# A change to a kernel

A Trainium2 kernel in raw Bass. Each change is traced through the code before it is run; then its result is given, and at the end why.

## The inputs

From the reference program:

~~~python
kernel_name = 'mk_prb_d1_jaxref_r8_1775c2'
~~~

The reference program's inputs, by name, type and shape:

~~~text
L0_attn_hidden_states: float32 [8, 256, 128]
L0_attn_Wq: float32 [128, 128]
L0_attn_Wf: float32 [128, 128]
L0_attn_Wi: float32 [128, 128]
L0_attn_g_weight: float32 [128]
L0_attn_Wo: float32 [128, 128]
L0_ffn_centroids: float32 [8, 128]
L0_ffn_Wp: float32 [128, 128]
L0_ffn_bp: float32 [128]
L0_ffn_W1: float32 [8, 128, 512]
L0_ffn_b1: float32 [8, 512]
L0_ffn_W2: float32 [8, 512, 128]
L0_ffn_b2: float32 [8, 128]
~~~

## The kernel

This version passes the check below. Parts that the changes do not touch are left out, as marked.

~~~python
from contextlib import ExitStack
import numpy as np
import concourse.bass as bass
from concourse import mybir
F32 = mybir.dt.float32
F32R = mybir.dt.float32r
BF16 = mybir.dt.bfloat16
I32 = mybir.dt.int32
U32 = mybir.dt.uint32
ALU = mybir.AluOpType
ACT = mybir.ActivationFunctionType
AX = mybir.AxisListType
P = 128
def gla_and_routed_experts(
    nc: bass.Bass,
    x_in: bass.AP,
    wq_in: bass.AP,
    wf_in: bass.AP,
    wi_in: bass.AP,
    gw_in: bass.AP,
    wo_in: bass.AP,
    cent_in: bass.AP,
# ... lines 23 to 29 left out
):
    BATCH, T, D = x_in.shape
    H = 8
    DK = D // H
    E, _, F = w1_in.shape
    N = BATCH * T
    NB = N // P
    GB = 2
    G = BATCH // GB
    GT = GB * T
    BPG = GT // P
    TOPK = 2
    PAIRS = TOPK * NB
    TILES = (N * TOPK + E * (P - 1)) // P
    FC = F // P
    BANK = 512
    TP = T + 2
    QUAD = 4
    QUADS = DK // QUAD
    STEPS = G * DK
    LN_EPS = RMS_EPS = 1e-5
    MAX_NORM, BALL_EPS, NORM_CAP = 0.95, 1e-7, 0.99
    ARG_MIN = float(np.float32(1.0) + np.float32(BALL_EPS))
    FAR = 1e30
    RSQRT_GUESS = float(0x5F3759DF)
    NEWTON = 3
    WARM = 8
    QSCALE = float(DK) ** -0.5
    ROWS_OUT = TOPK * N
    SH = P.bit_length() - 1
    assert D == P and GB == 2 and GT == BANK and F == BANK and TILES == 39 and DK * H == D and N & (N - 1) == 0
    STATES = 4
    PRODUCTS = 2 * QUAD
    SPREADS = 8
    LAG = 6
    XRS = 6
    XTS = 3
    W1S = 8
    HGS = 3
    YBS = 4
    PER_TILE = 2 * FC + 1
    UNITS_OF_STEPS, STEPS_OF_UNITS = 20, 3
    FIRST_STEP = 4
    UNITS = (TILES + 1) * PER_TILE
    SUMS_AT = (7, 9, 11, 13)
    VALUES_AT = (9, 11, 13, 15)
    DIAGONALS_FROM = 20
    DV_ROW = 576
    xn_dram = nc.dram_tensor("normalised_rows", (N, D), F32).ap()
    dv_dram = nc.dram_tensor("value_differences", (G, P, DV_ROW), F32).ap()
    ys_dram = nc.dram_tensor("expert_rows_out", (ROWS_OUT, D), F32).ap()
    with ExitStack() as ctx:
        def sb(name, shape, dt=F32):
            return ctx.enter_context(nc.sbuf_tensor(name, shape, dt))
        def sem(name):
            return ctx.enter_context(nc.semaphore(name))
        banks = ctx.enter_context(nc.psum_tensor("banks", [P, 8, BANK], F32))
        bank = [banks[:, i, :] for i in range(8)]
        differences = banks[:, 2:4, :].rearrange("p b t -> p (b t)")[:, BANK - TP:BANK + TP]
        turned_rows = [bank[i][:, 0:P] for i in range(2)]
        expert_out = [bank[2 + i][:, 0:P] for i in range(2)]
        first_out = [bank[6 + i] for i in range(2)]
        added, projected_out = bank[4], bank[5]
        norm2_ps = projected_out[:, 0:BPG]
        x_sb = sb("x_sb", [P, NB, D])
        acc = x_sb
        xn = sb("xn", [P, NB, D])
# ... lines 97 to 119 left out
        b2 = sb("b2", [P, E, D])
        warm = sb("warm", [P, 1])
        ident = sb("ident", [P, P])
        centre = sb("centre", [P, P])
        turn_q = sb("turn_q", [P, P])
        ones = sb("ones", [P, P])
        before = sb("before", [P, P])
        head_of = sb("head_of", [P, H])
        head_ones = sb("head_ones", [P, D])
        gather = sb("gather", [P, QUADS, QUAD * H])
# ... lines 130 to 136 left out
        q_t = sb("q_t", [P, G, GT])
        x_t = q_t
        gate = sb("gate", [P, BATCH, TP])
        v_t = sb("v_t", [P, G, GT])
        dv = [sb(f"dv{i}", [P, GB, TP]) for i in range(SPREADS)]
# ... lines 142 to 147 left out
        o_sq = sb("o_sq", [P, GT])
        att = sb("att", [P, G - 1, GT])
        rms = sb("rms", [P, 3, NB])
        cent = sb("cent", [E + 1, D])
        cp_bp = sb("cp_bp", [P, E + 1])
        cp_prod = sb("cp_prod", [P, 2 * E + 1])
        zz = sb("zz", [P, NB])
# ... lines 155 to 192 left out
        y_rows = sb("y_rows", [P, TOPK, NB, D])
# ... lines 194 to 196 left out
        weigh = xn[:].rearrange("p (k n) d -> p k n d", k=TOPK)
# ... lines 198 to 202 left out
        s_b2 = sem("s_b2")
        s_wo = sem("s_wo")
        s_w2 = sem("s_w2")
        s_const = sem("s_const")
# ... lines 207 to 226 left out
        s_proj = sem("s_proj")
        s_taken = sem("s_taken")
# ... lines 229 to 244 left out
        s_scan = sem("s_scan")
        s_qs = sem("s_qs")
        s_red = sem("s_red")
        s_qv = sem("s_qv")
        s_ot = sem("s_ot")
        s_osq = sem("s_osq")
        s_norm = sem("s_norm")
        s_att = sem("s_att")
        s_att_sb = sem("s_att_sb")
        s_mean = sem("s_mean")
        s_rms = sem("s_rms")
        s_acc = sem("s_acc")
        s_xs = [sem(f"s_xs{i}") for i in range(XRS)]
        s_b2f = sem("s_b2f")
        s_w1of = [sem(f"s_w1of{i}") for i in range(W1S)]
        s_primed = sem("s_primed")
        s_tr = sem("s_tr")
        s_xst = sem("s_xst")
        s_l1 = sem("s_l1")
        s_hg = sem("s_hg")
        s_l2 = sem("s_l2")
        s_yb = sem("s_yb")
# ... lines 267 to 269 left out
        s_fin = sem("s_fin")
# ... lines 271 to 276 left out
        def in_quads(a):
            return a.rearrange("p (c q h) -> p c q h", c=QUAD, h=H)
        def by_quad(a):
            return a.rearrange("p (h q c) -> p c q h", h=H, c=QUAD)
        def tiles_of(g):
            return slice(g * BPG, (g + 1) * BPG)
        def batches_of(g):
            return slice(g * GB, (g + 1) * GB)
        PROJ = [("d", 0, 2), ("f", 0, 4), ("d", 1, 2), ("f", 1, 5), ("d", 2, 2), ("f", 2, 6), ("d", 3, 2), ("f", 3, 4)]
        PROJ += [("q", g, (5, 6, 4, 5)[g]) for g in range(G)]
        PROJ += [("i", g, (6, 4, 5, 6)[g]) for g in range(G)]
        PROJ += [("s", g, 5) for g in range(G)]
        RC = E + 1
        bp = cp_bp[:, E:E + 1]
        Z_BANK, PER_BANK, Z_BANKS = 2, 3, 6
        def z_of(n):
            return banks[:, Z_BANK + n // PER_BANK, n % PER_BANK * (D + RC):(n % PER_BANK + 1) * (D + RC)]
        def route_columns(first, last):
            return banks[:, Z_BANK:Z_BANK + Z_BANKS - 1, 0:PER_BANK * (D + RC)].rearrange("p b (n c) -> p b n c", c=D + RC)[:, :, :, first:last]
        def channels(g):
            return xn_t[:, batches_of(g), 1:T + 1]
        def following(g):
            return xn_t[:, batches_of(g), 2:T + 2]
        def taken(kind, g):
            return 1 + [k for k, (a, b, _) in enumerate(PROJ) if (a, b) == (kind, g)][0]
        def last_in_bank(k):
            earlier = [m for m in range(k) if PROJ[m][2] == PROJ[k][2]]
            return 1 + earlier[-1] if earlier else 0
        def first_of(j):
            return j % QUAD * QUADS * H + j // QUAD * H
        def units_by(n):
            return min(max(n - FIRST_STEP + 1, 0) * UNITS_OF_STEPS // STEPS_OF_UNITS, UNITS)
        def slot_after(n):
            return -(-units_by(n) // PER_TILE)
        def second_layer_step(t):
            return [n for n in range(STEPS) if units_by(n) >= (t + 1) * PER_TILE + 2 * FC][0]
        def expert_registers(engine, name, first, last):
            regs = [engine.alloc_register(f"{name}_{t}") for t in range(first, last)]
            engine.load(regs, own[0:1, first:last])
            return [engine.snap(r, min_val=0, max_val=E - 1) for r in regs]
        EACH_LOAD = 8
        RSQRT_STEPS = 2 + 3 * NEWTON
        EARLY = G - 1
        LAST_GATHER_AT, ADD_AT, OUTPUT_AT, NORMS_AT, MEAN_AT = 1, 2, 3, 6, 8
        FINISH_EACH = 2
        BY_PE, LAST = (0, 1), (3, 2)
        made = {}
        block = ctx.enter_context(nc.Block())
        @block.gpsimd
        def _(pool):
            V = nc.gpsimd
            count = [0]
            def link(ins, name=None):
                count[0] += 1
                ins.then_inc(s_const, 1)
                pool.wait_ge(s_const, count[0])
                if name:
                    made[name] = count[0]
            link(V.memset(ones[:], 1.0), "ones")
            link(V.memset(ident[:], 0.0))
            link(V.affine_select(out=ident[:], in_=ident[:], compare_op=ALU.not_equal, fill=1.0,
                                 base=0, pattern=[[-1, P]], channel_multiplier=1), "ident")
            link(V.tensor_scalar(centre[:], ident[:], 1.0 / D, None, ALU.subtract), "centre")
            link(V.memset(xn_t[:, :, 0:1], 0.0))
            link(V.memset(xn_t[:, :, T + 1:T + 3], 0.0))
            link(V.memset(gate[:, :, 0:1], 0.0))
            link(V.memset(gate[:, :, T + 1:TP], 0.0), "edges")
# ... lines 344 to 370 left out
            def fetch_rows(t):
                if t >= XRS:
                    pool.wait_ge(s_tr, t - XRS + 1)
                V.indirect_dma_start(
                    out=xs[t % XRS][:], out_offset=None, in_=xn_dram,
                    in_offset=bass.IndirectOffsetOnAxis(ap=source[:, t:t + 1], axis=0)).then_inc(s_xs[t % XRS], 16)
# ... lines 377 to 379 left out
            def return_rows(t):
                pool.wait_ge(s_yb, t + 1)
                pool.reg_add(limit, last_row, 0)
                V.indirect_dma_start(
                    out=ys_dram, out_offset=bass.IndirectOffsetOnAxis(ap=place[:, t:t + 1], axis=0),
                    in_=yb[t % YBS], in_offset=None, bounds_check=pool.snap(limit, min_val=0, max_val=ROWS_OUT - 1),
                    oob_is_err=False).then_inc(s_ys[t % YBS], 16)
            def values(g):
                pool.wait_ge(s_taken, taken("s", g))
                V.tensor_tensor(q_v[:, g, :], q_sum[:, g, :], v_t[:, g, :], ALU.mult).then_inc(s_qv, 1)
# ... lines 390 to 419 left out
            def send_rows(g):
                sp.wait_ge(s_xn, g + 1)
                sp.dma_start(xn_rows[:, tiles_of(g), :], xn[:, tiles_of(g), :]).then_inc(s_xd, 16)
            def send_differences(g):
                sp.wait_ge(s_taken, taken("d", g))
                sp.dma_start(dv_dram[g, :, 0:GB * TP], dv_rows[g]).then_inc(s_dvs[g], 16)
            def load_differences(n):
                g, j = n // DK, n % DK
                if n % DK == 0:
                    sp.wait_ge(s_dvs[g], 16)
                if n >= SPREADS:
                    sp.wait_ge(s_scan, n - SPREADS + 1)
                sp.dma_start(dv[n % SPREADS][:].rearrange("p b t -> p (b t)"),
                             bass.AP(tensor=dv_dram.tensor, offset=(g * P + first_of(j)) * DV_ROW,
                                     ap=[[DV_ROW, H], [0, DK], [1, GB * TP]])).then_inc(s_dv[n % SPREADS], 16)
# ... lines 435 to 445 left out
            def load_w1(t, e):
                sp.dma_start(w1_of[t % W1S][:], w1_in[bass.ds(e, 1), :, :].rearrange("o d f -> (o d) f")).then_inc(s_w1of[t % W1S], 16)
# ... lines 448 to 471 left out
        def _(act):
            A = nc.scalar
# ... lines 474 to 478 left out
            def channel_raw(g):
                act.wait_ge(s_xr, g + 1)
                A.copy(x_t[:, g, :], bank[g % 2][:]).then_inc(s_xt, 1)
            def squares_of_projection(n):
                act.wait_ge(s_zp, n // PER_BANK + 1)
                A.activation(qstate[:, n // BPG, n % BPG * D:(n % BPG + 1) * D], z_of(n)[:, 0:D], ACT.Square, accum_out=zz[:, n:n + 1]).then_inc(s_zq, 1)
# ... lines 485 to 502 left out
            def normalise(g):
                for n in range(g * BPG, (g + 1) * BPG):
                    last = A.activation(xn[:, n, :], x_sb[:, n, :], ACT.Identity, bias=shift[:, n:n + 1], scale=rstd[:, n:n + 1])
                last.then_inc(s_xn, 1)
            def channel_major(g):
                act.wait_ge(s_xtp, g + 1)
                A.copy(channels(g), bank[g % 2][:].rearrange("p (b t) -> p b t", b=GB)).then_inc(s_xnt, 1)
            def take(kind, g):
                k = taken(kind, g) - 1
                b = PROJ[k][2]
                act.wait_ge(s_proj, k + 1)
                rows = bank[b][:].rearrange("p (b t) -> p b t", b=GB)
                if kind == "d":
                    A.copy(dv_rows[g], differences).then_inc(s_taken, 1)
                elif kind == "i":
                    A.copy(v_t[:, g, :], bank[b][:]).then_inc(s_taken, 1)
                elif kind == "f":
                    A.activation(gate[:, batches_of(g), 1:T + 1], rows, ACT.Sigmoid).then_inc(s_taken, 1)
                elif kind == "q":
                    A.activation(q_t[:, g, :], bank[b][:], ACT.Silu).then_inc(s_taken, 1)
                else:
                    A.copy(q_sum[:, g, :], bank[b][:]).then_inc(s_taken, 1)
# ... lines 525 to 539 left out
            take("f", 2)
            take("d", 3)
            take("f", 3)
            take("q", 0)
            take("q", 1)
            act.wait_ge(s_const, made["slots"])
            act.wait_ge(s_tile, 1)
            A.activation(told[:, 0:TILES, :], in_tile[:], ACT.Copy, scale=token_no[:, 0:1]).then_inc(s_told_a, 1)
            act.wait_ge(s_b1g, 1)
            A.copy(b1[:].rearrange("p e c -> p (e c)"), bank[1][:, 0:E * FC]).then_inc(s_b1, 1)
            A.copy(gwo_q[:], bank[1][:, P:P + D]).then_inc(s_gwo, 1)
            take("q", 2)
            take("q", 3)
            for g in range(G):
                take("i", g)
            def turned(t):
                act.wait_ge(s_tr, t + 1)
                if t >= XTS:
                    act.wait_ge(s_l1, t - XTS + 1)
                A.copy(xs_t[t % XTS][:], turned_rows[t % 2]).then_inc(s_xst, 1)
            def gelu(t, e):
                act.wait_ge(s_l1, t + 1)
                if t >= HGS:
                    act.wait_ge(s_l2, t - HGS + 1)
                for c in range(FC):
                    last = A.activation(hg[t % HGS][:, c * P:(c + 1) * P], first_out[t % 2][:, c * P:(c + 1) * P], ACT.Gelu,
                                        bias=b1[:, bass.ds(e, 1), c:c + 1].rearrange("p o c -> p (o c)"))
                last.then_inc(s_hg, 1)
            def bias(t, e):
                if t >= 2:
                    act.wait_ge(s_yb, t - 1)
                A.copy(expert_out[t % 2], b2[:, bass.ds(e, 1), :].rearrange("p o d -> p (o d)")).then_inc(s_b2f, 1)
            def expert_rows(t):
                act.wait_ge(s_l2, t + 1)
                if t >= YBS:
                    act.wait_ge(s_ys[t % YBS], 16 * (t // YBS))
                A.copy(yb[t % YBS], expert_out[t % 2]).then_inc(s_yb, 1)
            def squares(g):
                act.wait_ge(s_ot, g + 1)
                if g > 0:
                    act.wait_ge(s_norm, g)
                A.activation(o_sq[:], o_t[:], ACT.Square).then_inc(s_osq, 1)
            def attended(g):
                act.wait_ge(s_att, g + 1)
                A.copy(att[:, g, :], projected_out[:]).then_inc(s_att_sb, 1)
            def weights_on_diagonals(i):
                for k in range(TOPK):
                    A.activation(weigh[:, k, i, :], ident[:], ACT.Copy, scale=weight[:, k, i:i + 1]).then_inc(s_diag, 1)
            act.wait_ge(s_own, 1)
            act.wait_ge(s_b2, 16)
            owner = []
            def expert_of(t):
                if t == len(owner):
                    owner.extend(expert_registers(act, "b_of", t, min(t + EACH_LOAD, TILES)))
                return owner[t]
            act.wait_ge(s_primed, 1)
            bias(0, expert_of(0))
            bias(1, expert_of(1))
            turned(0)
            turned(1)
            for s in range(TILES + 1):
                for g in range(G):
                    if s == slot_after(SUMS_AT[g]):
                        take("s", g)
                for g in range(EARLY):
                    if s == slot_after((g + 1) * DK + LAST_GATHER_AT):
                        squares(g)
# ... lines 607 to 614 left out
                    gelu(s, expert_of(s))
                if s > 0:
                    expert_rows(s - 1)
                    if s + 1 < TILES:
                        bias(s + 1, expert_of(s + 1))
                if s + 2 < TILES:
                    turned(s + 2)
            for g in BY_PE:
                act.wait_ge(s_ysum, g + 1)
                A.copy(acc[:, tiles_of(g), :].rearrange("p n d -> p (n d)"), bank[g][:]).then_inc(s_fin, 1)
                act.wait_ge(s_fin, g + 1)
                act.dma_start(out_rows[:, tiles_of(g), :], acc[:, tiles_of(g), :]).then_inc(s_out_a, 16)
        @block.tensor
        def _(pe):
            M = nc.tensor
            pe.wait_ge(s_const, made["ones"])
            for _ in range(WARM):
                M.matmul(bank[6][:, 0:P], ones[:], ones[:], start=True, stop=True)
            pe.wait_ge(s_const, made["ident"])
            def turn_raw(g):
                pe.wait_ge(s_x[g], 16)
                if g >= 2:
                    pe.wait_ge(s_xt, g - 1)
                for j in range(BPG):
                    last = M.transpose(bank[g % 2][:, j * P:(j + 1) * P], x_sb[:, g * BPG + j, :], ident[:])
                last.then_inc(s_xr, 1)
            def routing_product(n):
                pe.wait_ge(s_xt, n // BPG + 1)
                ins = M.matmul(z_of(n), x_t[:, n // BPG, n % BPG * P:(n % BPG + 1) * P], wz[:], start=True, stop=True)
                if n % PER_BANK == PER_BANK - 1 or n == NB - 1:
                    ins.then_inc(s_zp, 1)
# ... lines 646 to 666 left out
            def turn_group(g):
                pe.wait_ge(s_xn, g + 1)
                pe.wait_ge(s_xt, G)
                if g >= 2:
                    pe.wait_ge(s_xnt, g - 1)
                for j in range(BPG):
                    last = M.transpose(bank[g % 2][:, j * P:(j + 1) * P], xn[:, g * BPG + j, :], ident[:])
                last.then_inc(s_xtp, 1)
            weights_of = {"i": wi_q, "f": wf, "q": wq}
            def project(kind, g):
                k = taken(kind, g) - 1
                b = PROJ[k][2]
                if last_in_bank(k):
                    pe.wait_ge(s_taken, last_in_bank(k))
                if kind == "d":
                    pe.wait_ge(s_xnt, g + 1)
                    for i in range(GB):
                        rows = xn_t[:, g * GB + i, :]
                        M.matmul(differences[:, i * TP:(i + 1) * TP], wi_q[:], rows[:, 0:TP], start=True, stop=False)
                        last = M.matmul(differences[:, i * TP:(i + 1) * TP], wi_neg[:], rows[:, 1:TP + 1], start=False, stop=True)
                    last.then_inc(s_proj, 1)
                elif kind == "s":
                    pe.wait_ge(s_taken, taken("q", g))
                    M.matmul(bank[b][:], head_ones[:], q_t[:, g, :], start=True, stop=True).then_inc(s_proj, 1)
                else:
                    M.matmul(bank[b][:], weights_of[kind][:], following(g) if kind == "i" else channels(g), start=True, stop=True).then_inc(s_proj, 1)
# ... lines 693 to 715 left out
            pe.wait_ge(s_b1in, 16)
            pe.wait_ge(s_const, made["gwo"])
            pe.wait_ge(s_xnt, G)
            M.transpose(bank[1][:, 0:E * FC], b1_rows[:], ident[0:E * FC, 0:E * FC])
            M.matmul(bank[1][:, P:P + D], turn_q[:], gwo[:], start=True, stop=True).then_inc(s_b1g, 1)
            def gather_quad(k):
                q = k % QUADS
                if q == 0 and k > 0:
                    pe.wait_ge(s_ot, k // QUADS)
                for c in range(QUAD):
                    n = k * QUAD + c
                    pe.wait_ge(s_qs, n + 1)
                    last = M.matmul(added[32 * c:32 * (c + 1), :], gather[:, q, :], qstate[:, n % PRODUCTS, :],
                                    start=(q == 0), stop=(q == QUADS - 1), tile_position=(0, 32 * c))
                last.then_inc(s_red, 1)
            def output(g):
                pe.wait_ge(s_ot, g + 1)
                if g == 0:
                    pe.wait_ge(s_taken, len(PROJ))
                else:
                    pe.wait_ge(s_att_sb, g)
                    pe.wait_ge(s_mean, g)
                for j in range(BPG):
                    last = M.matmul(projected_out[:, j * D:(j + 1) * D], o_t[:, j * P:(j + 1) * P], gwo_q[:], start=True, stop=True)
                last.then_inc(s_att, 1)
            def norms(g, ps):
                pe.wait_ge(s_osq, g + 1)
                for j in range(BPG):
                    last = M.matmul(ps[:, j:j + 1], o_sq[:, j * P:(j + 1) * P], ones[:, 0:1], start=True, stop=True)
                last.then_inc(s_norm, 1)
# ... lines 746 to 753 left out
            project("q", 3)
            for g in range(G):
                project("i", g)
            def expert_turn(t):
                if t >= 2:
                    pe.wait_ge(s_xst, t - 1)
                pe.wait_ge(s_xs[t % XRS], 16 * (t // XRS + 1))
                M.transpose(turned_rows[t % 2], xs[t % XRS][:], ident[:]).then_inc(s_tr, 1)
            def first_layer(t, c):
                if c == 0:
                    pe.wait_ge(s_w1of[t % W1S], 16 * (t // W1S + 1))
                    pe.wait_ge(s_xst, t + 1)
                    if t >= 2:
                        pe.wait_ge(s_hg, t - 1)
                ins = M.matmul(first_out[t % 2][:, c * P:(c + 1) * P], w1_of[t % W1S][:, c * P:(c + 1) * P],
                               xs_t[t % XTS][:], start=True, stop=True)
                if c == FC - 1:
                    ins.then_inc(s_l1, 1)
            def second_layer(t, e, c):
                if c == 0:
                    pe.wait_ge(s_hg, t + 1)
                    pe.wait_ge(s_b2f, t + 1)
                ins = M.matmul(expert_out[t % 2], hg[t % HGS][:, c * P:(c + 1) * P],
                               w2[:, bass.ds(e, 1), c * D:(c + 1) * D].rearrange("p o f -> p (o f)"),
                               start=False, stop=(c == FC - 1), skip_group_check=True)
                if c == FC - 1:
                    ins.then_inc(s_l2, 1)
            owner = []
            def unit(u):
                s, part = u // PER_TILE, u % PER_TILE
                if part < FC:
                    if s < TILES:
                        first_layer(s, part)
                elif part < 2 * FC:
                    if s > 0:
                        if s - 1 == len(owner):
                            owner.extend(expert_registers(pe, "w2_of", s - 1, min(s - 1 + EACH_LOAD, TILES)))
                        second_layer(s - 1, owner[s - 1], part - FC)
                elif s + 2 < TILES:
                    expert_turn(s + 2)
            pe.wait_ge(s_const, made["gather"])
            pe.wait_ge(s_const, made["head_ones"])
            for n in range(STEPS):
                if n == FIRST_STEP:
                    pe.wait_ge(s_taken, taken("i", G - 1))
                    pe.wait_ge(s_own, 1)
                    pe.wait_ge(s_b1, 1)
                    pe.wait_ge(s_w2, 16)
                    for rows in expert_out:
                        last = M.matmul(rows, ident[:], ident[:], start=True, stop=True)
                    last.then_inc(s_primed, 1)
                    expert_turn(0)
                    expert_turn(1)
                begin, end = units_by(n - 1), units_by(n)
                half = (begin + end) // 2
                for u in range(begin, half):
                    unit(u)
                if n in SUMS_AT:
                    project("s", SUMS_AT.index(n))
                if n % QUAD == 1 and n > QUAD:
                    gather_quad((n - 1) // QUAD - 1)
                if n > DK and n % DK == OUTPUT_AT:
                    pe.wait_ge(s_gwo, 1)
                    output(n // DK - 1)
                if n > DK and n % DK == NORMS_AT:
                    pe.wait_ge(s_att_sb, n // DK)
                    norms(n // DK - 1, norm2_ps)
                for u in range(half, end):
                    unit(u)
            gather_quad(STEPS // QUAD - 1)
            output(G - 1)
            norms(G - 1, added[:, 0:BPG])
            pe.wait_ge(s_diag, TOPK * BPG * len(BY_PE))
            for g in BY_PE:
                pe.wait_ge(s_acc, g + 1)
                pe.wait_ge(s_yg[g], 16 * TOPK)
                for j in range(BPG):
                    n = g * BPG + j
                    M.matmul(bank[g][:, j * D:(j + 1) * D], ident[:], acc[:, n, :], start=True, stop=False)
                    for k in range(TOPK):
                        last = M.matmul(bank[g][:, j * D:(j + 1) * D], weigh[:, k, n, :], y_rows[:, k, n, :],
                                        start=False, stop=(k == TOPK - 1))
                last.then_inc(s_ysum, 1)
        @block.vector
        def _(dve):
            V = nc.vector
            chain = [0]
            def settled(ins):
                chain[0] += 1
                ins.then_inc(s_dve, 1)
                return chain[0]
            def link(ins):
                dve.wait_ge(s_dve, settled(ins))
            def rsqrt(y, x, t):
                yield V.tensor_scalar(t.bitcast(I32), x.bitcast(I32), 1, None, ALU.logical_shift_right)
                yield V.tensor_scalar(y.bitcast(I32), t.bitcast(I32), -1.0, RSQRT_GUESS, ALU.mult, ALU.add)
                for _ in range(NEWTON):
                    yield V.tensor_tensor(t, y, y, ALU.mult)
                    yield V.scalar_tensor_tensor(out=t, in0=t, scalar=-0.5, in1=x, op0=ALU.mult, op1=ALU.mult)
                    yield V.scalar_tensor_tensor(out=y, in0=t, scalar=1.5, in1=y, op0=ALU.add, op1=ALU.mult)
# ... lines 854 to 877 left out
            def spans(first, last):
                for g in range(first, last):
                    dve.wait_ge(s_x[g], 16)
                    for n in range(g * BPG, (g + 1) * BPG):
                        yield V.bn_stats(stats[:, n, :], x_sb[:, n, :])
            def aggregate(first, last):
                for n in range(first * BPG, last * BPG):
                    ins = V.bn_aggr(mean_var[:, n, :], stats[:, n, :])
                return ins
# ... lines 887 to 910 left out
            def tok(a):
                return a[:].unsqueeze(2).to_broadcast([P, NB, E])
            def exp(a):
                return a.unsqueeze(1).to_broadcast([P, NB, E])
# ... lines 915 to 1016 left out
            def lanes(h):
                ks = slice(h * NB, (h + 1) * NB)
                V.tensor_tensor(in_lane[:, :, ks], lane[:, ks].unsqueeze(1).to_broadcast([P, P, NB]), lane_no[:, :, ks], ALU.is_equal).then_inc(s_lane, 1)
# ... lines 1020 to 1027 left out
            def places():
                dve.wait_ge(s_inv, 1)
                link(V.tensor_copy(token_of[:], bank[7][:, 0:TILES]))
                link(V.scalar_tensor_tensor(out=place_f[:], in0=bank[7][:, TILES:2 * TILES], scalar=-float(P), in1=token_of[:], op0=ALU.mult, op1=ALU.subtract))
                link(V.tensor_scalar(place[:], place_f[:], float(ROWS_OUT), None, ALU.add))
                V.tensor_scalar(source[:], place[:], N - 1, None, ALU.bitwise_and).then_inc(s_place, 1)
            def scan(n):
                g = n // DK
                dve.wait_ge(s_dv[n % SPREADS], 16 * (n // SPREADS + 1))
                dve.wait_ge(s_taken, taken("f", g))
                if n < G:
                    dve.wait_ge(s_dvs[n], 16)
                if n >= STATES:
                    dve.wait_ge(s_qs, n - STATES + 1)
                V.tensor_tensor_scan(state[n % STATES][:].rearrange("p b t -> p (b t)"),
                                     gate[:, batches_of(g), :].rearrange("p b t -> p (b t)"),
                                     dv[n % SPREADS][:].rearrange("p b t -> p (b t)"), 0.0, ALU.mult, ALU.add).then_inc(s_scan, 1)
            def times_q(n):
                g = n // DK
                dve.wait_ge(s_scan, n + 1)
                dve.wait_ge(s_taken, taken("q", g))
                if n >= PRODUCTS:
                    dve.wait_ge(s_red, n // QUAD - 1)
                V.tensor_tensor(qstate[:, n % PRODUCTS, :].rearrange("p (b t) -> p b t", b=GB), state[n % STATES][:, :, 1:T + 1],
                                q_t[:, g, :].rearrange("p (b t) -> p b t", b=GB), ALU.mult).then_inc(s_qs, 1)
            def add_up(g):
                dve.wait_ge(s_red, (g + 1) * QUADS)
                dve.wait_ge(s_qv, g + 1)
                if g > 0:
                    dve.wait_ge(s_att, g)
                    dve.wait_ge(s_osq, g)
                V.tensor_tensor(o_t[:], added[:], q_v[:, g, :], ALU.add).then_inc(s_ot, 1)
            def mean(g, ps):
                dve.wait_ge(s_norm, g + 1)
                V.tensor_scalar(rms[:, 0, tiles_of(g)], ps, 1.0 / D, RMS_EPS, ALU.mult, ALU.add).then_inc(s_mean, 1)
            def add_attention(n, rows):
                return V.scalar_tensor_tensor(out=acc[:, n, :], in0=rows, scalar=rms[:, 1, n:n + 1], in1=x_sb[:, n, :], op0=ALU.mult, op1=ALU.add)
            def roots(first, last, done):
                tiles = slice(first * BPG, last * BPG)
                dve.wait_ge(s_mean, last)
                for k, ins in enumerate(rsqrt(rms[:, 1, tiles], rms[:, 0, tiles], rms[:, 2, tiles])):
                    ins.then_inc(s_rms, 1)
                    yield
                    dve.wait_ge(s_rms, done + k + 1)
            def finish_early():
                yield from roots(0, EARLY, 0)
                dve.wait_ge(s_att_sb, EARLY)
                for g in range(EARLY):
                    for j in range(BPG):
                        ins = add_attention(g * BPG + j, att[:, g, j * D:(j + 1) * D])
                        if j == BPG - 1:
                            ins.then_inc(s_acc, 1)
                        yield
            def add_rows(g, k):
                for n in range(g * BPG, (g + 1) * BPG):
                    ins = V.scalar_tensor_tensor(out=acc[:, n, :], in0=y_rows[:, k, n, :], scalar=weight[:, k, n:n + 1],
                                                 in1=acc[:, n, :], op0=ALU.mult, op1=ALU.add)
                return ins
            finishing = finish_early()
            scan(0)
            for n in range(STEPS):
# ... lines 1089 to 1092 left out
                for half in range(2):
                    if n < DK:
                        next(of_tokens, None)
                    elif n >= EARLY * DK + MEAN_AT:
                        if n == EARLY * DK + MEAN_AT and half == 0:
                            mean(EARLY - 1, norm2_ps)
                        else:
                            for _ in range(FINISH_EACH):
                                next(finishing, None)
                    elif n % DK == MEAN_AT and half == 0:
                        mean(n // DK - 1, norm2_ps)
                    if half == 0:
                        times_q(n)
                if n > DK and n % DK == ADD_AT:
# ... lines 1107 to 1112 left out
            add_up(g)
            dve.wait_ge(s_ot, G)
            V.tensor_tensor(o_sq[:], o_t[:], o_t[:], ALU.mult).then_inc(s_osq, 1)
            link(add_rows(g, 1))
            mean(g, added[:, 0:BPG])
            for _ in roots(g, G, RSQRT_STEPS):
                pass
            dve.wait_ge(s_att, G)
            for j in range(BPG):
                ins = add_attention(g * BPG + j, projected_out[:, j * D:(j + 1) * D])
            ins.then_inc(s_last, 1)
            dve.wait_ge(s_acc, EARLY)
            for g in LAST[1:]:
                dve.wait_ge(s_yg[g], 16 * TOPK)
                link(add_rows(g, 0))
                add_rows(g, 1).then_inc(s_last, 1)
_INS = ["L0_attn_hidden_states", "L0_attn_Wq", "L0_attn_Wf", "L0_attn_Wi", "L0_attn_g_weight", "L0_attn_Wo",
        "L0_ffn_centroids", "L0_ffn_Wp", "L0_ffn_bp", "L0_ffn_W1", "L0_ffn_b1", "L0_ffn_W2", "L0_ffn_b2"]
def kernel(**inputs):
# ... lines 1132 to 1137 left out
    for name in _INS:
        a = _np.ascontiguousarray(inputs[name])
        arrays[f"in_{name}_dram"] = a
        args.append(nc.dram_tensor(f"in_{name}_dram", a.shape, _mybir.dt.from_np(a.dtype), kind="ExternalInput").ap())
    shape = inputs["L0_attn_hidden_states"].shape
    args.append(nc.dram_tensor("out_0_dram", shape, _mybir.dt.float32, kind="ExternalOutput").ap())
# ... lines 1144 to 1147 left out
~~~

## The check

Each version is built for the chip and then run in the instruction-level simulator with its race detector on. The run must end, and the outputs must be finite and agree with the reference within bounds. A version can fail by a data race, a semaphore race, a deadlock, NaN or inf, wrong values, a read of memory that it has not written, or a refusal by the build. The simulator fills memory that was never written with NaN and refuses most reads of bytes that still belong to an earlier tile. The race detector takes semaphore waits and drains, with what follows from them, as order. Queue order serves between TensorE's matmuls and transposes, except in the row-tile case below; on another engine it does not order a compute instruction's write after an earlier compute instruction's read, whatever the distance. It also counts as data races, when nothing orders them, two engines on one PSUM bank and 32-partition quadrant, reads included; two matmuls from different row tiles of one tiling mode into one bank and quadrant; and two Pool instructions in which different Q7 cores both read or both write the same 16 partitions, the cores being counted from each operand's start partition. A wait on an engine's compute instruction covers its earlier compute instructions. Most reads of SBUF or PSUM bytes last written under another tensor's name are refused, padding included.

## Change 1, to the kernel above

~~~diff
--- before.py
+++ after.py
@@ -71,7 +71,6 @@
     UNITS_OF_STEPS, STEPS_OF_UNITS = 20, 3
     FIRST_STEP = 4
     UNITS = (TILES + 1) * PER_TILE
-    SUMS_AT = (7, 9, 11, 13)
     VALUES_AT = (9, 11, 13, 15)
     DIAGONALS_FROM = 20
     DV_ROW = 576
@@ -86,11 +85,12 @@
         banks = ctx.enter_context(nc.psum_tensor("banks", [P, 8, BANK], F32))
         bank = [banks[:, i, :] for i in range(8)]
         differences = banks[:, 2:4, :].rearrange("p b t -> p (b t)")[:, BANK - TP:BANK + TP]
-        turned_rows = [bank[i][:, 0:P] for i in range(2)]
-        expert_out = [bank[2 + i][:, 0:P] for i in range(2)]
+        gate_now, q_now = differences, bank[5]
+        expert_out = [bank[i][:, 0:P] for i in range(2)]
+        turned_rows = [bank[i][:, P:2 * P] for i in range(2)]
+        norm2_ps = [bank[i][:, 2 * P:2 * P + BPG] for i in range(2)]
         first_out = [bank[6 + i] for i in range(2)]
-        added, projected_out = bank[4], bank[5]
-        norm2_ps = projected_out[:, 0:BPG]
+        added = projected_out = bank[4]
         x_sb = sb("x_sb", [P, NB, D])
         acc = x_sb
         xn = sb("xn", [P, NB, D])
@@ -123,6 +123,7 @@
         centre = sb("centre", [P, P])
         turn_q = sb("turn_q", [P, P])
         ones = sb("ones", [P, P])
+        first_row = sb("first_row", [P, P])
         before = sb("before", [P, P])
         head_of = sb("head_of", [P, H])
         head_ones = sb("head_ones", [P, D])
@@ -148,6 +149,7 @@
         o_sq = sb("o_sq", [P, GT])
         att = sb("att", [P, G - 1, GT])
         rms = sb("rms", [P, 3, NB])
+        norm2 = sb("norm2", [P, (G - 1) * BPG])
         cent = sb("cent", [E + 1, D])
         cp_bp = sb("cp_bp", [P, E + 1])
         cp_prod = sb("cp_prod", [P, 2 * E + 1])
@@ -255,9 +257,9 @@
         s_rms = sem("s_rms")
         s_acc = sem("s_acc")
         s_xs = [sem(f"s_xs{i}") for i in range(XRS)]
-        s_b2f = sem("s_b2f")
         s_w1of = [sem(f"s_w1of{i}") for i in range(W1S)]
-        s_primed = sem("s_primed")
+        s_gate = sem("s_gate")
+        s_qin = sem("s_qin")
         s_tr = sem("s_tr")
         s_xst = sem("s_xst")
         s_l1 = sem("s_l1")
@@ -283,9 +285,7 @@
         def batches_of(g):
             return slice(g * GB, (g + 1) * GB)
         PROJ = [("d", 0, 2), ("f", 0, 4), ("d", 1, 2), ("f", 1, 5), ("d", 2, 2), ("f", 2, 6), ("d", 3, 2), ("f", 3, 4)]
-        PROJ += [("q", g, (5, 6, 4, 5)[g]) for g in range(G)]
-        PROJ += [("i", g, (6, 4, 5, 6)[g]) for g in range(G)]
-        PROJ += [("s", g, 5) for g in range(G)]
+        PROJ += [(kind, g, (0, 6, 4)[(G * k + g) % 3]) for k, kind in enumerate("qis") for g in range(G)]
         RC = E + 1
         bp = cp_bp[:, E:E + 1]
         Z_BANK, PER_BANK, Z_BANKS = 2, 3, 6
@@ -310,6 +310,8 @@
             return -(-units_by(n) // PER_TILE)
         def second_layer_step(t):
             return [n for n in range(STEPS) if units_by(n) >= (t + 1) * PER_TILE + 2 * FC][0]
+        def norms_before(g):
+            return [t for t in range(TILES) if (t + 1) * PER_TILE + FC >= units_by((g + 1) * DK + NORMS_AT - 1)][0]
         def expert_registers(engine, name, first, last):
             regs = [engine.alloc_register(f"{name}_{t}") for t in range(first, last)]
             engine.load(regs, own[0:1, first:last])
@@ -317,7 +319,7 @@
         EACH_LOAD = 8
         RSQRT_STEPS = 2 + 3 * NEWTON
         EARLY = G - 1
-        LAST_GATHER_AT, ADD_AT, OUTPUT_AT, NORMS_AT, MEAN_AT = 1, 2, 3, 6, 8
+        LAST_GATHER_AT, ADD_AT, OUTPUT_AT, NORMS_AT, ROOTS_AT = 1, 2, 3, 6, 9
         FINISH_EACH = 2
         BY_PE, LAST = (0, 1), (3, 2)
         made = {}
@@ -337,6 +339,8 @@
             link(V.affine_select(out=ident[:], in_=ident[:], compare_op=ALU.not_equal, fill=1.0,
                                  base=0, pattern=[[-1, P]], channel_multiplier=1), "ident")
             link(V.tensor_scalar(centre[:], ident[:], 1.0 / D, None, ALU.subtract), "centre")
+            link(V.memset(first_row[:], 0.0))
+            link(V.memset(first_row[0:1, :], 1.0))
             link(V.memset(xn_t[:, :, 0:1], 0.0))
             link(V.memset(xn_t[:, :, T + 1:T + 3], 0.0))
             link(V.memset(gate[:, :, 0:1], 0.0))
@@ -540,7 +544,11 @@
             take("f", 2)
             take("d", 3)
             take("f", 3)
+            act.wait_ge(s_taken, taken("f", G - 1))
+            A.copy(gate_now, gate[:, batches_of(0), :].rearrange("p b t -> p (b t)")).then_inc(s_gate, 1)
             take("q", 0)
+            act.wait_ge(s_taken, taken("q", 0))
+            A.copy(q_now[:], q_t[:, 0, :]).then_inc(s_qin, 1)
             take("q", 1)
             act.wait_ge(s_const, made["slots"])
             act.wait_ge(s_tile, 1)
@@ -552,6 +560,8 @@
             take("q", 3)
             for g in range(G):
                 take("i", g)
+            for g in range(G):
+                take("s", g)
             def turned(t):
                 act.wait_ge(s_tr, t + 1)
                 if t >= XTS:
@@ -565,12 +575,11 @@
                     last = A.activation(hg[t % HGS][:, c * P:(c + 1) * P], first_out[t % 2][:, c * P:(c + 1) * P], ACT.Gelu,
                                         bias=b1[:, bass.ds(e, 1), c:c + 1].rearrange("p o c -> p (o c)"))
                 last.then_inc(s_hg, 1)
-            def bias(t, e):
-                if t >= 2:
-                    act.wait_ge(s_yb, t - 1)
-                A.copy(expert_out[t % 2], b2[:, bass.ds(e, 1), :].rearrange("p o d -> p (o d)")).then_inc(s_b2f, 1)
             def expert_rows(t):
                 act.wait_ge(s_l2, t + 1)
+                for g in range(EARLY):
+                    if t == norms_before(g):
+                        A.copy(norm2[:, tiles_of(g)], norm2_ps[t % 2]).then_inc(s_mean, 1)
                 if t >= YBS:
                     act.wait_ge(s_ys[t % YBS], 16 * (t // YBS))
                 A.copy(yb[t % YBS], expert_out[t % 2]).then_inc(s_yb, 1)
@@ -586,21 +595,14 @@
                 for k in range(TOPK):
                     A.activation(weigh[:, k, i, :], ident[:], ACT.Copy, scale=weight[:, k, i:i + 1]).then_inc(s_diag, 1)
             act.wait_ge(s_own, 1)
-            act.wait_ge(s_b2, 16)
             owner = []
             def expert_of(t):
                 if t == len(owner):
                     owner.extend(expert_registers(act, "b_of", t, min(t + EACH_LOAD, TILES)))
                 return owner[t]
-            act.wait_ge(s_primed, 1)
-            bias(0, expert_of(0))
-            bias(1, expert_of(1))
             turned(0)
             turned(1)
             for s in range(TILES + 1):
-                for g in range(G):
-                    if s == slot_after(SUMS_AT[g]):
-                        take("s", g)
                 for g in range(EARLY):
                     if s == slot_after((g + 1) * DK + LAST_GATHER_AT):
                         squares(g)
@@ -615,13 +617,11 @@
                     gelu(s, expert_of(s))
                 if s > 0:
                     expert_rows(s - 1)
-                    if s + 1 < TILES:
-                        bias(s + 1, expert_of(s + 1))
                 if s + 2 < TILES:
                     turned(s + 2)
             for g in BY_PE:
                 act.wait_ge(s_ysum, g + 1)
-                A.copy(acc[:, tiles_of(g), :].rearrange("p n d -> p (n d)"), bank[g][:]).then_inc(s_fin, 1)
+                A.copy(acc[:, tiles_of(g), :].rearrange("p n d -> p (n d)"), bank[6 + g][:]).then_inc(s_fin, 1)
                 act.wait_ge(s_fin, g + 1)
                 act.dma_start(out_rows[:, tiles_of(g), :], acc[:, tiles_of(g), :]).then_inc(s_out_a, 16)
         @block.tensor
@@ -721,7 +721,7 @@
             def gather_quad(k):
                 q = k % QUADS
                 if q == 0 and k > 0:
-                    pe.wait_ge(s_ot, k // QUADS)
+                    pe.wait_ge(s_att_sb, k // QUADS)
                 for c in range(QUAD):
                     n = k * QUAD + c
                     pe.wait_ge(s_qs, n + 1)
@@ -730,11 +730,6 @@
                 last.then_inc(s_red, 1)
             def output(g):
                 pe.wait_ge(s_ot, g + 1)
-                if g == 0:
-                    pe.wait_ge(s_taken, len(PROJ))
-                else:
-                    pe.wait_ge(s_att_sb, g)
-                    pe.wait_ge(s_mean, g)
                 for j in range(BPG):
                     last = M.matmul(projected_out[:, j * D:(j + 1) * D], o_t[:, j * P:(j + 1) * P], gwo_q[:], start=True, stop=True)
                 last.then_inc(s_att, 1)
@@ -754,9 +749,13 @@
             project("q", 3)
             for g in range(G):
                 project("i", g)
+            for g in range(G):
+                project("s", g)
             def expert_turn(t):
                 if t >= 2:
                     pe.wait_ge(s_xst, t - 1)
+                if t >= 4:
+                    pe.wait_ge(s_yb, t - 3)
                 pe.wait_ge(s_xs[t % XRS], 16 * (t // XRS + 1))
                 M.transpose(turned_rows[t % 2], xs[t % XRS][:], ident[:]).then_inc(s_tr, 1)
             def first_layer(t, c):
@@ -772,10 +771,16 @@
             def second_layer(t, e, c):
                 if c == 0:
                     pe.wait_ge(s_hg, t + 1)
-                    pe.wait_ge(s_b2f, t + 1)
+                    pe.wait_ge(s_xst, min(t + 3, TILES))
+                    if t >= 2:
+                        pe.wait_ge(s_yb, t - 1)
+                    for g in range(EARLY):
+                        if t == norms_before(g):
+                            norms(g, norm2_ps[t % 2])
+                    M.matmul(expert_out[t % 2], first_row[:], b2[:, bass.ds(e, 1), :].rearrange("p o d -> p (o d)"), start=True, stop=False)
                 ins = M.matmul(expert_out[t % 2], hg[t % HGS][:, c * P:(c + 1) * P],
                                w2[:, bass.ds(e, 1), c * D:(c + 1) * D].rearrange("p o f -> p (o f)"),
-                               start=False, stop=(c == FC - 1), skip_group_check=True)
+                               start=False, stop=(c == FC - 1))
                 if c == FC - 1:
                     ins.then_inc(s_l2, 1)
             owner = []
@@ -795,43 +800,37 @@
             pe.wait_ge(s_const, made["head_ones"])
             for n in range(STEPS):
                 if n == FIRST_STEP:
-                    pe.wait_ge(s_taken, taken("i", G - 1))
+                    pe.wait_ge(s_taken, len(PROJ))
+                    pe.wait_ge(s_b2, 16)
                     pe.wait_ge(s_own, 1)
                     pe.wait_ge(s_b1, 1)
                     pe.wait_ge(s_w2, 16)
-                    for rows in expert_out:
-                        last = M.matmul(rows, ident[:], ident[:], start=True, stop=True)
-                    last.then_inc(s_primed, 1)
                     expert_turn(0)
                     expert_turn(1)
                 begin, end = units_by(n - 1), units_by(n)
                 half = (begin + end) // 2
                 for u in range(begin, half):
                     unit(u)
-                if n in SUMS_AT:
-                    project("s", SUMS_AT.index(n))
                 if n % QUAD == 1 and n > QUAD:
                     gather_quad((n - 1) // QUAD - 1)
                 if n > DK and n % DK == OUTPUT_AT:
                     pe.wait_ge(s_gwo, 1)
                     output(n // DK - 1)
-                if n > DK and n % DK == NORMS_AT:
-                    pe.wait_ge(s_att_sb, n // DK)
-                    norms(n // DK - 1, norm2_ps)
                 for u in range(half, end):
                     unit(u)
             gather_quad(STEPS // QUAD - 1)
             output(G - 1)
-            norms(G - 1, added[:, 0:BPG])
+            pe.wait_ge(s_yb, TILES)
+            norms(G - 1, norm2_ps[0])
             pe.wait_ge(s_diag, TOPK * BPG * len(BY_PE))
             for g in BY_PE:
                 pe.wait_ge(s_acc, g + 1)
                 pe.wait_ge(s_yg[g], 16 * TOPK)
                 for j in range(BPG):
                     n = g * BPG + j
-                    M.matmul(bank[g][:, j * D:(j + 1) * D], ident[:], acc[:, n, :], start=True, stop=False)
+                    M.matmul(bank[6 + g][:, j * D:(j + 1) * D], ident[:], acc[:, n, :], start=True, stop=False)
                     for k in range(TOPK):
-                        last = M.matmul(bank[g][:, j * D:(j + 1) * D], weigh[:, k, n, :], y_rows[:, k, n, :],
+                        last = M.matmul(bank[6 + g][:, j * D:(j + 1) * D], weigh[:, k, n, :], y_rows[:, k, n, :],
                                         start=False, stop=(k == TOPK - 1))
                 last.then_inc(s_ysum, 1)
         @block.vector
@@ -1034,22 +1033,27 @@
             def scan(n):
                 g = n // DK
                 dve.wait_ge(s_dv[n % SPREADS], 16 * (n // SPREADS + 1))
-                dve.wait_ge(s_taken, taken("f", g))
+                if n % DK == 0 and g > 0:
+                    dve.wait_ge(s_taken, taken("f", g))
+                    V.tensor_copy(gate_now, gate[:, batches_of(g), :].rearrange("p b t -> p (b t)")).then_inc(s_gate, 1)
+                dve.wait_ge(s_gate, g + 1)
                 if n < G:
                     dve.wait_ge(s_dvs[n], 16)
                 if n >= STATES:
                     dve.wait_ge(s_qs, n - STATES + 1)
                 V.tensor_tensor_scan(state[n % STATES][:].rearrange("p b t -> p (b t)"),
-                                     gate[:, batches_of(g), :].rearrange("p b t -> p (b t)"),
-                                     dv[n % SPREADS][:].rearrange("p b t -> p (b t)"), 0.0, ALU.mult, ALU.add).then_inc(s_scan, 1)
+                                     gate_now, dv[n % SPREADS][:].rearrange("p b t -> p (b t)"), 0.0, ALU.mult, ALU.add).then_inc(s_scan, 1)
             def times_q(n):
                 g = n // DK
+                if n % DK == 0 and g > 0:
+                    dve.wait_ge(s_taken, taken("q", g))
+                    V.tensor_copy(q_now[:], q_t[:, g, :]).then_inc(s_qin, 1)
                 dve.wait_ge(s_scan, n + 1)
-                dve.wait_ge(s_taken, taken("q", g))
+                dve.wait_ge(s_qin, g + 1)
                 if n >= PRODUCTS:
                     dve.wait_ge(s_red, n // QUAD - 1)
                 V.tensor_tensor(qstate[:, n % PRODUCTS, :].rearrange("p (b t) -> p b t", b=GB), state[n % STATES][:, :, 1:T + 1],
-                                q_t[:, g, :].rearrange("p (b t) -> p b t", b=GB), ALU.mult).then_inc(s_qs, 1)
+                                q_now.rearrange("p (b t) -> p b t", b=GB), ALU.mult).then_inc(s_qs, 1)
             def add_up(g):
                 dve.wait_ge(s_red, (g + 1) * QUADS)
                 dve.wait_ge(s_qv, g + 1)
@@ -1057,20 +1061,23 @@
                     dve.wait_ge(s_att, g)
                     dve.wait_ge(s_osq, g)
                 V.tensor_tensor(o_t[:], added[:], q_v[:, g, :], ALU.add).then_inc(s_ot, 1)
-            def mean(g, ps):
-                dve.wait_ge(s_norm, g + 1)
-                V.tensor_scalar(rms[:, 0, tiles_of(g)], ps, 1.0 / D, RMS_EPS, ALU.mult, ALU.add).then_inc(s_mean, 1)
+            def mean(first, last, sums):
+                tiles = slice(first * BPG, last * BPG)
+                V.tensor_scalar(rms[:, 0, tiles], sums, 1.0 / D, RMS_EPS, ALU.mult, ALU.add).then_inc(s_rms, 1)
             def add_attention(n, rows):
                 return V.scalar_tensor_tensor(out=acc[:, n, :], in0=rows, scalar=rms[:, 1, n:n + 1], in1=x_sb[:, n, :], op0=ALU.mult, op1=ALU.add)
             def roots(first, last, done):
                 tiles = slice(first * BPG, last * BPG)
-                dve.wait_ge(s_mean, last)
+                dve.wait_ge(s_rms, done)
                 for k, ins in enumerate(rsqrt(rms[:, 1, tiles], rms[:, 0, tiles], rms[:, 2, tiles])):
                     ins.then_inc(s_rms, 1)
                     yield
                     dve.wait_ge(s_rms, done + k + 1)
             def finish_early():
-                yield from roots(0, EARLY, 0)
+                dve.wait_ge(s_mean, EARLY)
+                mean(0, EARLY, norm2[:])
+                yield
+                yield from roots(0, EARLY, 1)
                 dve.wait_ge(s_att_sb, EARLY)
                 for g in range(EARLY):
                     for j in range(BPG):
@@ -1093,14 +1100,9 @@
                 for half in range(2):
                     if n < DK:
                         next(of_tokens, None)
-                    elif n >= EARLY * DK + MEAN_AT:
-                        if n == EARLY * DK + MEAN_AT and half == 0:
-                            mean(EARLY - 1, norm2_ps)
-                        else:
-                            for _ in range(FINISH_EACH):
-                                next(finishing, None)
-                    elif n % DK == MEAN_AT and half == 0:
-                        mean(n // DK - 1, norm2_ps)
+                    elif n >= EARLY * DK + ROOTS_AT:
+                        for _ in range(FINISH_EACH):
+                            next(finishing, None)
                     if half == 0:
                         times_q(n)
                 if n > DK and n % DK == ADD_AT:
@@ -1114,8 +1116,9 @@
             dve.wait_ge(s_ot, G)
             V.tensor_tensor(o_sq[:], o_t[:], o_t[:], ALU.mult).then_inc(s_osq, 1)
             link(add_rows(g, 1))
-            mean(g, added[:, 0:BPG])
-            for _ in roots(g, G, RSQRT_STEPS):
+            dve.wait_ge(s_norm, G)
+            mean(g, G, norm2_ps[0])
+            for _ in roots(g, G, RSQRT_STEPS + 2):
                 pass
             dve.wait_ge(s_att, G)
             for j in range(BPG):
~~~

### Trace

1. Hunks in order.
- `SUMS_AT` is dropped.
- Banks: `gate_now = differences` (banks 2 and 3), `q_now = bank[5]`; `expert_out`, `turned_rows` and `norm2_ps` share banks 0 and 1 at columns 0, 128 and 256; `added` and `projected_out` are both bank 4.
- New SBUF tiles: `first_row`, `norm2`. `s_b2f` and `s_primed` give way to `s_gate` and `s_qin`.
- `PROJ`: q, i, s rotate over banks 0, 6, 4. `norms_before` is added; `ROOTS_AT` is 9.
- Pool fills `first_row`.
- ACT: first copies into `gate_now` and `q_now`; `take("s")` moved early; `bias` removed; `norm2` copied in `expert_rows`; final sums read from bank 6+g.
- PE: `gather_quad` waits `s_att_sb`; `output` loses waits; `expert_turn` and `second_layer` gain waits, norms and a bias matmul; priming goes; the tail uses banks 6 and 7.
- DVE: `scan` and `times_q` copy a new gate and q into PSUM per group; `mean`, `roots` and `finish_early` are recounted.

2. Sizes: GT=512 and GB=2 give T=256, TP=258; G=4, DK=16, STEPS=64, NB=16, EARLY=3. `gate_now` is 516 fp32 wide, columns 254 to 769 of banks 2 and 3. A scan takes one PSUM input and one SBUF input, and `times_q` likewise; the Trainium skill's PSUM page allows VectorE at most one PSUM tensor input, so both are legal.

3. Projection banks: q = 0,6,4,0; i = 6,4,0,6; s = 4,0,6,4. Does q0 overwrite transposes ACT still reads in bank 0? `project("d", 3)` waits `s_xnt` for 4, and d3 stands before q0 in PROJ. Other reuse waits on `last_in_bank(k)`. The PE issue lines for q0 to q2 are left out, as is any other hidden use of banks 2, 3 and 5.

4. First ACT copies. `take("d", 3)` read banks 2 and 3; `act.wait_ge(s_taken, taken("f", G - 1))` is 8 and d3 is 7, so that read is finished. Bank 5 held f1, count 4; the wait for `taken("q", 0)`, 9, covers it. DVE then waits `s_gate` 1 and `s_qin` 1 before it can increment either, so ACT and DVE increments are ordered.

5. Banks 0 and 1. `second_layer(t)` writes bank t%2. ACT's read of the turned rows t+2 is covered by `s_xst` ≥ t+3; its read of expert rows t-2 by `s_yb` ≥ t-1. `expert_turn(t)` waits `s_xst` t-1 and `s_yb` t-3. At slot s it turns s+2, whose bank last held expert s-2, i.e. `s_yb` ≥ s-1: matched. The turn follows part 2*FC-1, so its clearing of bits falls outside an open group; turn s+2 is in the other bank from second_layer(s-1) anyway.

6. Bias value: `first_row` has row 0 ones, so the product is b2 row 0 broadcast on all partitions, with start=True, and the FC matmuls add to it. Norms go before that start, and their data survives because only bits are cleared. `first_row` is linked before "gather", which PE waits for.

7. Could the new waits cycle? units_by(17)=93 gives slot 11 for squares(0); units_by(21)=120 gives `norms_before(0)`=12, run in slot 13, after squares. gather_quad(4) is at n=21 and needs `s_att_sb` 1; output(0) is issued at n=19. ACT needs expert_rows(10), whose last unit 106 falls in step 20. The attended call is in left-out lines; no cycle is visible. For g=2, t is 36, in slot 37, after squares(2) at slot 34. `s_mean` 3 at DVE's n=57 is therefore reachable.

8. Bank 4: `output(g)` follows `s_ot`, the next gather follows `s_att_sb`, and `add_up` still waits `s_att`. Clean. `s_rms`: mean gives 1, eleven steps give 12, the last mean gives 13, and `RSQRT_STEPS + 2` is 13. The 24 yields fit the 28 calls from n=57 to 63. `o_sq` is rewritten after `s_mean` 3, which covers norms(2).

9. Now the DVE copies. At n=16 `scan` runs `dve.wait_ge(s_taken, taken("f", g))` and then `V.tensor_copy(gate_now, ...)`. `scan(15)` read `gate_now` on the same queue. Queue order does not order a VectorE write after an earlier read here, so a wait must show scan(15) finished. The call of later scans lies in left-out lines; `scan(0)` before the loop, with `times_q(n)` waiting `s_scan` n+1, points to a scan(n+1) issued at the head of the loop, in the lines just above `for half`.

10. With that order the queue is scan(15), times_q(14), scan(16). times_q(14) waits `s_scan` ≥ 15, which covers scans 0 to 14 only. scan(16) waits `s_dv[0]` ≥ 48; SP issued that load after `s_scan` ≥ 16-8+1 = 9. The `s_taken` value is old. The `s_qs` ≥ 13 wait comes after the copy and would cover only times_q(12). Might `of_tokens` links help? They run only for n < DK; at scan(32) and scan(48) nothing of the kind runs, and there the latest `s_scan` value waited for is 31 and 47, one short.

11. The same question for `q_now`: times_q(16) copies into bank 5 after only a `s_taken` wait, while times_q(15) read it. times_q(15) makes `s_qs` 16. scan(17), issued before, waits `s_qs` ≥ 14, and `s_gate` ≥ 2, whose increment came from the copy issued before times_q(15). Nothing covers times_q(15). The old operands were SBUF tiles never rewritten in these loops, so no such wait existed.

12. Counter-case: were scan(n+1) issued after times_q(n), `s_scan` 16 would precede the gate copy, and `s_gate` 2 would cover times_q(15) before the q copy. Both would then close. The pre-issued scan(0) makes that order less likely.

13. Weighing: banks, counts and accumulation groups hold. The unordered rewrites of `gate_now` and `q_now` at every group change are met first, with the left-out scan call as the remaining doubt. The forecast is a data race on DVE, write after read in PSUM.

Verdict before the run: it fails with a data race (chance of passing: 24 in 100).

### Result

The version failed with a data race.

~~~text
RaceCondition: Single-core race (core 0)
READ(head_ones) without proper synchronization with prior op WRITE(head_ones) which is Pool instruction #33, but this READ is only synchronized with Pool instructions through #29.
Prior Instruction I-110 :  PL TensorCopy wait:S[s_const]>=27 out=[dt.float32@head_ones_set:[[128, 128], [1, 128]]] in=[dt.float32@head_of_set:[[8, 128], [0, 16], [1, 8]]]  update:S[s_const]++1
Current Instruction I-2813 :  PE Matmult wait:S[s_taken]>=9 out=[dt.float32@banks_set+2048:[[4096, 128], [1, 512]]] in=[dt.float32@q_t_set:[[2048, 128], [1, 512]], dt.float32@head_ones_set:[[128, 128], [1, 128]]] start_tensor_calc=True stop_tensor_calc=True tile_size=(128, 128) tile_position=(0, 0)  update:S[s_proj]++1
~~~

## Trying a fix

The message pairs Pool instruction #33, the TensorCopy writing `head_ones`, with PE's I-2813, ordered only through Pool #29. I-2813 waits `s_taken` 9, which is `taken("q", 0)`, and writes bank 4 (2048 / 512): it is `project("s", 0)`. The change moved the four s projections ahead of `pe.wait_ge(s_const, made["head_ones"])`, formerly passed before the step loop issued them. That wait must precede the early loop; once suffices for all four. The same slip, a use with no wait behind it, stands in the reused PSUM operands: the copies into `gate_now` and `q_now` follow reads by scan n-1 and `times_q(n - 1)` on DVE, where queue order is not enough. Each copy needs n counts of `s_scan` or `s_qs`; the call order of scans is likely, being left out.

~~~diff
--- before.py
+++ after.py
@@ -750,4 +750,5 @@
             for g in range(G):
                 project("i", g)
+            pe.wait_ge(s_const, made["head_ones"])
             for g in range(G):
                 project("s", g)
@@ -1036,4 +1037,5 @@
                 if n % DK == 0 and g > 0:
                     dve.wait_ge(s_taken, taken("f", g))
+                    dve.wait_ge(s_scan, n)
                     V.tensor_copy(gate_now, gate[:, batches_of(g), :].rearrange("p b t -> p (b t)")).then_inc(s_gate, 1)
                 dve.wait_ge(s_gate, g + 1)
@@ -1048,4 +1050,5 @@
                 if n % DK == 0 and g > 0:
                     dve.wait_ge(s_taken, taken("q", g))
+                    dve.wait_ge(s_qs, n)
                     V.tensor_copy(q_now[:], q_t[:, g, :]).then_inc(s_qin, 1)
                 dve.wait_ge(s_scan, n + 1)
~~~

The earlier wait orders the `head_ones` write before all s projections. At each group change n scans, then n products, precede the copies, so the new counts are reachable and cover the last readers. Pool's write waits on its own `s_const` count, and nothing shown makes it wait for TensorE, so a deadlock is unlikely. The remaining risk is a later fault hidden by this stop, in the shared banks 0 and 1 or in left-out lines; the printed counts there recount cleanly. Chance of passing: 77 in 100.

The patched version passed the check.

The run confirms that the early wait ends the reported race, a cure; the patched version was not run on a chip. TensorE now holds the first sum until Pool has written the weights, order that the sum needs. The old `head_ones` wait stays below, now redundant. The reason given for the `s_scan` and `s_qs` waits rests on a guessed call order in left-out lines: no run tested them alone, so their need is unproven.

## Why change 1 failed

The deciding rule, from the check, is that two engines are ordered only by waits, drains and what follows from them. Before the change, the sums ran inside the step loop at `SUMS_AT`, behind the wait for their weights. The Trainium skill's architecture page calls unsynchronised access to one memory a real hazard: a chip could read stale bytes if Pool is late (not run), so the objection is not merely formal.

The trace in hindsight. The forecast of a data race was right, but by a wrong cause: no step tested the moved sums' weights. Step 3 checked only banks, and step 6 followed `first_row` alone.

Step 13 is false in "are met first" and in its forecast of a write after a read in PSUM on DVE: the first reported race was TensorE's read of an SBUF tile that Pool writes.

Steps 9 to 11 name a second fault, the rewrites of `gate_now` and `q_now`, resting on a guessed left-out call of scan(n+1). Their counts hold if that call comes before `times_q(n)`, but no run shows that race. The patched version waits for `s_scan` and `s_qs` to reach n, 16 at the first group change, which covers the last readers in either call order. The call order stays unsettled.

To carry over. When a call moves earlier on an engine's queue, list every operand it reads or writes and check that the producer of each one it reads, constants built by Pool included, and the earlier users of each one it writes are still ordered before it.
